# Gated recurrence, log-space gated cumulative sum and condition-adapted feed-forward layer

A Trainium2 kernel in Tile, and a series of changes to it. Each change is traced through the code, then its result is given.

The first part is a loop of `T + 1` = 257 steps under `tc.manual_schedule()`: TensorE forms gate products in the `p_0` and `p_1` PSUM tiles, ScalarE applies Sigmoid and Tanh, VectorE runs short scans and block transposes, and GpSimd adds the residual into `X2`. Side work is placed at fixed steps by the tables `transfers`, `products`, `moves`, `additions`, `sigmoids` and `sums`; it builds the per-row matrices in the DRAM tiles `adapted` and stores the gates of six of the eight time chunks in the DRAM tiles `waiting`. The second part runs `NG + 2` = 10 turns over the word list `TURN`, taking groups of four rows through late gates, logarithms, scans, exponentials and two products with the matrices in `matrices[row]`. Tile orders each access after the earlier conflicting accesses of the same tile and gives slots to tiles by tag; `after` adds some explicit waits.

## The inputs

The reference program's inputs, by name, type and shape:

~~~text
x: float32 [32, 256, 256]
cond_1024: float32 [32, 256]
L0_cond_W_z: float32 [256, 256]
L0_cond_U_z: float32 [256, 256]
L0_cond_C_z: float32 [256, 256]
L0_cond_b_z: float32 [256]
L0_cond_W_r: float32 [256, 256]
L0_cond_U_r: float32 [256, 256]
L0_cond_C_r: float32 [256, 256]
L0_cond_b_r: float32 [256]
L0_cond_W: float32 [256, 256]
L0_cond_U: float32 [256, 256]
L0_cond_C: float32 [256, 256]
L0_cond_b: float32 [256]
L1_cond_W: float32 [256, 512]
L1_cond_b: float32 [256]
L1_cond_alpha: float32 [256]
L2_cond_W_f: float32 [256, 256]
L2_cond_b_f: float32 [256]
L2_cond_W_i: float32 [256, 256]
L2_cond_b_i: float32 [256]
L2_cond_W_h: float32 [256, 256]
L2_cond_b_h: float32 [256]
L3_cond_base_up: float32 [256, 256]
L3_cond_base_down: float32 [256, 256]
L3_cond_ln_gamma: float32 [256]
L3_cond_ln_beta: float32 [256]
L3_cond_W1: float32 [256, 256]
L3_cond_bias1: float32 [256]
L3_cond_W2: float32 [256, 8192]
L3_cond_bias2: float32 [8192]
~~~

## The kernel

This version passes the check below.

~~~python
from contextlib import ExitStack
import concourse.bass as bass
import concourse.tile as tile
from concourse import mybir
from concourse.masks import make_identity
from concourse._compat import with_exitstack
FP = mybir.dt.float32
BF = mybir.dt.bfloat16
AF = mybir.ActivationFunctionType
ALU = mybir.AluOpType
AX = mybir.AxisListType
PSUM = bass.MemoryType.PSUM
P = 128
B = 32
T = 256
D = 256
NC = D // P
TB = 8
Q = 4
SQ = P // Q
S = D // Q
NB = T // TB
R = 8
GB = 4
NG = B // GB
CT = 32
CB = 8
NH = T // CT
NW_H = 6
EPS = 1e-8
VECS = ["l1_alpha", "b_f", "b_i", "b_c", "gamma", "beta", "bias1"]
@with_exitstack
def kernel_body(ctx: ExitStack, tc: tile.TileContext, a, out: bass.AP):
    nc = tc.nc
    const = ctx.enter_context(tc.tile_pool(name="const", bufs=1))
    big = ctx.enter_context(tc.tile_pool(name="big", bufs=1))
    def load_w(pool, name):
        w = pool.tile([P, NC, D], FP, name=f"w_{name}", tag=f"w_{name}")
        nc.sync.dma_start(out=w, in_=a[name].rearrange("(k p) e -> p k e", p=P))
        return w
    ident = const.tile([P, P], FP, name="ident")
    make_identity(nc, ident)
    anew = const.tile([P, NC, T], FP, name="anew")
    eps_ln = const.tile([P, 1], FP, name="eps_ln")
    eps_log = const.tile([P, 1], FP, name="eps_log")
    eps_sq = const.tile([P, 1], FP, name="eps_sq")
    condT = const.tile([P, NC, B], FP, name="condT")
    vecs = const.tile([P, len(VECS), NC], FP, name="vecs")
    def flat(x):
        return x.rearrange("p c b -> p (c b)")
    def vec(name, c):
        i = VECS.index(name)
        return vecs[:, i, c : c + 1]
    X2 = big.tile([P, NC, B, T], FP, name="X2")
    hyT = const.tile([P, NC, B], FP, name="hyT")
    dram = ctx.enter_context(tc.tile_pool(name="dram", bufs=1, space=bass.MemoryType.DRAM))
    w_ada = dram.tile([B, R * 4 * D], FP, name="w_ada")
    adapted = [dram.tile([GB, P, 2, NC * D], FP, name=f"adapted_{g}") for g in range(NG)]
    waiting = [dram.tile([P, 3, NC, NW_H, CB * CT], FP, name=f"gates_{q}") for q in range(B // CB)]
    w_f, w_i, w_n = (
        big.tile([P, NC, D], FP, name=f"w_{name}", tag=f"w_{name}")
        for name in ("W_f", "W_i", "W_c")
    )
    gu = ctx.enter_context(tc.tile_pool(name="gate_units", bufs=2))
    def load_gate_weights(w, name):
        nc.sync.dma_start(out=w, in_=a[name].rearrange("(k p) e -> p k e", p=P))
    def gate_product(ps, w, e, k, rows, h0, h1):
        nc.tensor.matmul(
            ps[:, 0 : (h1 - h0) * (rows.stop - rows.start) * CT].rearrange(
                "p (h b t) -> p h b t", h=h1 - h0, t=CT
            ),
            w[:, k, e * P : (e + 1) * P],
            X2[:, k, rows, h0 * CT : h1 * CT].rearrange("p b (h t) -> p h b t", t=CT),
            start=(k == 0),
            stop=(k == NC - 1),
        )
    def gate_unit(h, q, e, banks):
        t = {}
        def multiply(name, w, k):
            gate_product(banks[name], w, e, k, slice(q * CB, (q + 1) * CB), h, h + 1)
        def unit_tile(name):
            t[name] = gu.tile([P, CB * CT], FP, name=f"gate_{name}", tag=f"gate_{name}")
            return t[name]
        def sigmoid(name):
            nc.scalar.activation(
                unit_tile(name), banks[name], AF.Sigmoid, bias=vec("b_" + name, e)
            )
        def add_up():
            nc.vector.tensor_add(unit_tile("s"), t["f"], t["i"])
        def guard():
            nc.vector.scalar_tensor_tensor(
                unit_tile("g"), t["s"], EPS, t["f"], ALU.mult, ALU.add
            )
        def store(name):
            nc.sync.dma_start(out=waiting[q][:, "gsi".index(name), e, h], in_=t[name])
        return multiply, sigmoid, add_up, guard, store
    gi = ctx.enter_context(tc.tile_pool(name="gates_in", bufs=1))
    gated = {}
    def fetch_chunk(g, i, e):
        name = "gsi"[i]
        if e == 0:
            pool, bufs = (gp, 2) if i == 2 and g % 3 else (gi, 1)
            gated[name, g] = pool.tile(
                [P, NC, NH, GB * CT], FP, name=f"in_{name}", tag=f"in_{name}", bufs=bufs
            )
        q, half = divmod(g, CB // GB)
        cols = slice(half * GB * CT, (half + 1) * GB * CT)
        nc.sync.dma_start(out=gated[name, g][:, e, 0:NW_H], in_=waiting[q][:, i, e, :, cols])
    def fetch(g, i):
        for e in range(NC):
            fetch_chunk(g, i, e)
    am = ctx.enter_context(tc.tile_pool(name="matrices", bufs=4))
    matrices = {}
    def load_matrices(row, ms=slice(0, 2)):
        if ms.start == 0:
            matrices[row] = am.tile([P, 2 * NC * D], FP, name="wt", tag="wt").rearrange(
                "p (m c d) -> p m c d", m=2, d=D
            )
        nc.sync.dma_start(
            out=matrices[row][:, ms].rearrange("p m c d -> p m (c d)"),
            in_=adapted[row // GB][row % GB, :, ms],
        )
    with ExitStack() as rec:
        rw = rec.enter_context(tc.tile_pool(name="rec_w", bufs=1))
        xp = rec.enter_context(tc.tile_pool(name="rec_x", bufs=3))
        sp = rec.enter_context(tc.tile_pool(name="rec_s", bufs=6))
        ax = rec.enter_context(tc.tile_pool(name="aux", bufs=2))
        pa = rec.enter_context(tc.tile_pool(name="rec_pa", bufs=2, space=PSUM))
        ahead = ExitStack()
        ph_pool = ahead.enter_context(tc.tile_pool(name="ahead_ps", bufs=1, space=PSUM))
        U0, U1 = 2, 8
        U1_0 = 2
        CH = 256
        NW = R * 4 * D // (Q * CH)
        def four_banks(name):
            return px.tile([P, Q, 512], FP, name=name, tag="px")
        def chunk_tile(name):
            return [
                am.tile([P, Q * CH], FP, name=name, tag="wt").rearrange("p (j n) -> p j n", j=Q)
                for k in range(NC)
            ]
        def weights(name, g):
            w = rw.tile([P, NC, Q, g * S], FP, name=f"w_{name}", tag=f"w_{name}")
            return w, a[name].rearrange("(k p) j n -> p k j n", p=P)
        def load_wq(name, g):
            w, src = weights(name, g)
            nc.sync.dma_start(out=w, in_=src)
            return w
        xTs = {}
        def load_x(i):
            xTs[i] = xp.tile([P, NC, TB, B], FP, name=f"xT_{i}", tag="xT")
            nc.sync.dma_start(out=xTs[i], in_=a["xT"][:, i])
        transfers, products, moves, additions, sigmoids, sums = ({} for _ in range(6))
        def at(when, t, f, *args):
            when.setdefault(t, []).append((f, args))
        v, v2 = (rw.tile([P, Q, CH], FP, name=name) for name in ("v", "v2"))
        part, parts = (rw.tile([P, Q, CH], BF, name=name) for name in ("part", "parts"))
        def cast(dst, src, half):
            hs = slice(2 * half, 2 * half + 2)
            nc.vector.tensor_copy(dst[:, hs], src[:, hs])
        def rest(i, half):
            hs = slice(2 * half, 2 * half + 2)
            nc.vector.scalar_tensor_tensor(
                v2[:, hs], part[:, hs], masks[i], (v2 if i else v)[:, hs], ALU.mult, ALU.add
            )
        with tc.manual_schedule():
            nc.scalar.preload_act_table_set("sqrt_and_others")
            row = rw.tile([P, Q, CH], FP, name="row")
            nc.vector.memset(row, 0.0)
            first = rw.tile([P, B], FP, name="first")
            nc.gpsimd.memset(first, 0.0)
            nc.gpsimd.memset(first[0:1], 1.0)
            nc.gpsimd.memset(eps_ln, 1e-5)
            def load_row(src):
                nc.sync.dma_start(
                    out=row[0:1].rearrange("p j n -> p (j n)"), in_=src.partition_broadcast(1)
                )
            cond = rw.tile([B, D], FP, name="cond")
            nc.sync.dma_start(out=cond, in_=a["cond"])
            nc.sync.dma_start(out=condT, in_=a["condT"].rearrange("(k p) b -> p k b", p=P))
            nc.sync.dma_start(out=vecs, in_=a["vecs"])
            load_row(a["bias_rows"])
            w_c = [w[:, :, 0 : 3 * S] for w in chunk_tile("w_c")]
            for k in range(NC):
                nc.sync.dma_start(
                    out=w_c[k], in_=a["C_rzh"][k * P : (k + 1) * P]
                )
            w_1 = load_w(rw, "W1")
            load_x(0)
            w_x = load_wq("W_rzh", 3)
            w_urz = load_wq("U_rz", 2)
            w_uh = load_wq("U_h", 1)
            w_1z = load_wq("l1_Wz", 1)
            w_1h = load_wq("l1_Wh", 1)
            load_x(1)
            down = load_w(rw, "base_down")
            up = load_w(rw, "base_upT")
            masks = []
            for s in range(1, 3):
                mask = rw.tile([P, 1], FP, name=f"mask_{s}")
                nc.gpsimd.memset(mask, -1.0)
                nc.gpsimd.memset(mask[0 : s * B], 0.0)
                masks.append(mask)
            eye3f = rw.tile([P, B], FP, name="eye3f")
            for s in range(1, 3):
                nc.gpsimd.tensor_add(
                    eye3f,
                    ident[:, 0:B] if s == 1 else eye3f,
                    ident[:, s * B : (s + 1) * B],
                )
            eye3 = rw.tile([P, B], BF, name="eye3")
            nc.gpsimd.tensor_copy(eye3, eye3f)
            mu = rw.tile([B, 1], FP, name="mu")
            nc.vector.tensor_reduce(mu, cond, AX.X, ALU.add)
            nc.vector.tensor_scalar(mu, mu, 1.0 / D, None, ALU.mult)
            xc = rw.tile([B, D], FP, name="xc")
            nc.vector.tensor_scalar(xc, cond, mu, None, ALU.subtract)
            sq = rw.tile([B, D], FP, name="sq")
            nc.vector.tensor_mul(sq, xc, xc)
            var = rw.tile([B, 1], FP, name="var")
            nc.vector.tensor_reduce(var, sq, AX.X, ALU.add)
            sd = rw.tile([B, 1], FP, name="sd")
            nc.scalar.activation(sd, var, AF.Sqrt, bias=eps_ln[:B], scale=1.0 / D)
            nc.scalar.preload_act_table_set("gelu_and_others")
            rs = rw.tile([B, 1], FP, name="rs")
            nc.vector.reciprocal(rs, sd)
            nc.vector.tensor_scalar(xc, xc, rs, None, ALU.mult)
            leak = rw.tile([P, NC], FP, name="leak")
            i = VECS.index("l1_alpha")
            nc.gpsimd.tensor_scalar(leak, vecs[:, i], -1.0, 1.0, ALU.mult, ALU.add)
            def rows_into(ps, j0):
                for s in range(Q):
                    nc.tensor.matmul(
                        ps[s * B : (s + 1) * B],
                        first,
                        row[:, j0 : j0 + 2].rearrange("p j n -> p (j n)"),
                        start=True,
                        stop=False,
                        skip_group_check=True,
                        tile_position=(0, s * B),
                    )
            halves = [ph_pool.tile([P, 512], FP, name=f"pv_{half}") for half in range(2)]
            for half in range(2):
                rows_into(halves[half], 2 * half)
            pt, ph = (ph_pool.tile([P, NC, B], FP, name=name) for name in ("pt", "ph"))
            for k in range(NC):
                if k == 1:
                    for e in range(NC):
                        nc.tensor.transpose(pt[:, e], xc[:, e * P : (e + 1) * P], ident[:B, :B])
                for half, pv in enumerate(halves):
                    hs = slice(2 * half, 2 * half + 2)
                    for s in range(Q):
                        nc.tensor.matmul(
                            pv[s * B : (s + 1) * B].rearrange("p (j n) -> p j n", j=2)[
                                :, :, 0 : 3 * S
                            ],
                            condT[:, k, :],
                            w_c[k][:, hs, :],
                            start=False,
                            stop=False,
                            skip_group_check=True,
                            tile_position=(0, s * B),
                        )
            cT = rw.tile([P, NC, B], FP, name="cT")
            for k in range(NC):
                nc.vector.tensor_scalar(
                    cT[:, k], pt[:, k], vec("gamma", k), vec("beta", k), ALU.mult, ALU.add
                )
            for half, pv in enumerate(halves):
                hs = slice(2 * half, 2 * half + 2)
                nc.vector.tensor_copy(v[:, hs].rearrange("p j n -> p (j n)"), pv)
            cast(part, v, 0)
            cast(part, v, 1)
            rest(0, 0)
            for e in range(NC):
                for k in range(NC):
                    nc.tensor.matmul(
                        ph[:, e],
                        w_1[:, k, e * P : (e + 1) * P],
                        cT[:, k, :],
                        start=(k == 0),
                        stop=(k == NC - 1),
                    )
            for e in range(NC):
                nc.scalar.activation(hyT[:, e, :], ph[:, e], AF.Gelu, bias=vec("bias1", e))
            nc.scalar.preload_act_table_set("sigmoid_and_others")
            ahead.close()
        px = rec.enter_context(tc.tile_pool(name="aux_ps", bufs=1, space=PSUM))
        pg = px.tile([P, 2, CB * CT], FP, name="pg", tag="pg")
        for t, (f, *args) in (
            (1, (rest, 0, 1)),
            (2, (cast, part, v2, 0)),
            (3, (cast, part, v2, 1)),
            (4, (rest, 1, 0)),
            (5, (rest, 1, 1)),
            (6, (cast, parts, v2, 0)),
            (6, (cast, parts, v2, 1)),
        ):
            at(additions, t, f, *args)
        def piece(first, add, *args):
            t = max(first, piece.next)
            at(additions, t, add, *args)
            piece.next = t + 1
            return t
        piece.next = 0
        def ada_weights(n, t):
            c0 = n * Q * CH
            tiles = {}
            def load(k, half):
                if k == half == 0:
                    tiles["w2"] = chunk_tile("w2")
                hs = slice(2 * half, 2 * half + 2)
                at_col = c0 + 2 * half * CH
                nc.sync.dma_start(
                    out=tiles["w2"][k][:, hs],
                    in_=a["W2"][:, k, at_col : at_col + 2 * CH].rearrange(
                        "p (j n) -> p j n", j=2
                    ),
                )
            def load_bias():
                b2 = tiles["b2"] = ax.tile([P, CH], FP, name="b2", tag="b2")
                for j in range(Q):
                    nc.sync.dma_start(
                        out=b2[j * B : (j + 1) * B],
                        in_=a["bias2"][c0 + j * CH : c0 + (j + 1) * CH].partition_broadcast(B),
                    )
            def multiply(k):
                if k == 0:
                    tiles["pw"] = four_banks("pw")[:, 0, 0:CH]
                for j in range(Q):
                    done = nc.tensor.matmul(
                        tiles["pw"][j * B : (j + 1) * B],
                        hyT[:, k, :],
                        tiles["w2"][k][:, j, :],
                        start=(k == 0),
                        stop=(k == NC - 1),
                        skip_group_check=True,
                        tile_position=(0, j * B),
                    )
                return done
            def move():
                wn = tiles["wn"] = ax.tile([P, CH], FP, name="wn", tag="wn")
                nc.scalar.copy(wn, tiles["pw"])
            def add(half):
                wn, hs = tiles["wn"], bass.ts(half, CH // 2)
                return nc.gpsimd.tensor_add(wn[:, hs], wn[:, hs], tiles["b2"][:, hs])
            def store():
                for j in range(Q):
                    nc.sync.dma_start(
                        out=w_ada[:, c0 + j * CH : c0 + (j + 1) * CH],
                        in_=tiles["wn"][j * B : (j + 1) * B],
                    )
            for k in range(NC):
                for half in range(2):
                    at(transfers, t - 5 + 2 * k + half, load, k, half)
            at(transfers, t - 2, load_bias)
            for k in range(NC):
                at(products, t + k, multiply, k)
            at(moves, t + 2, move)
            for half in range(2):
                at(additions, t + 2 + half, add, half)
            at(transfers, t + 4, store)
        A1, B1, A2, B2 = range(4)
        CUTS = [slice(c * D // 5, (c + 1) * D // 5) for c in range(5)]
        wbs = {}
        def ada_rows(g):
            wb = wbs[g] = ax.tile([P, 4, D], FP, name="wb", tag="wb")
            for j in range(GB):
                nc.sync.dma_start(
                    out=wb[j * SQ : j * SQ + R],
                    in_=w_ada[g * GB + j].rearrange("(r s d) -> r s d", s=4, d=D),
                )
        def ada_matrix(g, m, c, t):
            left, right, base = ((A2, B2, down), (B1, A1, up))[m]
            pw = four_banks("pw")[:, :, 0:D]
            ws = {}
            def multiply():
                for j in range(GB):
                    rows = slice(j * SQ, j * SQ + R)
                    nc.tensor.matmul(
                        pw[:, j],
                        wbs[g][rows, left, c * P : (c + 1) * P],
                        wbs[g][rows, right, :],
                        start=True,
                        stop=True,
                        tile_position=(j * SQ, 0),
                    )
            def add(cut):
                if cut.start == 0:
                    ws[g] = ax.tile([P, GB, D], FP, name="wm", tag="wm")
                nc.vector.tensor_add(
                    ws[g][:, :, cut],
                    pw[:, :, cut],
                    base[:, c, cut].unsqueeze(1).to_broadcast([P, GB, cut.stop - cut.start]),
                )
            def store(j):
                nc.sync.dma_start(
                    out=adapted[g][j, :, m, c * D : (c + 1) * D], in_=ws[g][:, j]
                )
            at(products, t, multiply)
            for cut in CUTS:
                done = piece(t + 1, add, cut)
            for j in range(GB):
                at(transfers, done + 1 + j // 2, store, j)
            return done
        t = 5
        for n in range(NW):
            ada_weights(n, t)
            t += 4
        t += 4
        for g in range(NG):
            at(transfers, t - 3 if g == 0 else t - 8, ada_rows, g)
            for m in range(2):
                for c in range(NC):
                    t = 1 + ada_matrix(g, m, c, t)
        for i, (w, name) in enumerate(((w_f, "W_f"), (w_i, "W_i"), (w_n, "W_c"))):
            at(transfers, 26 + 2 * i, load_gate_weights, w, name)
        free = [t for t in range(CT + 3, T) if t not in products]
        free = sorted(free + list(range(T - 24, T - 4, 2)))
        stored = {}
        for h in range(NW_H):
            for q in range(B // CB):
                for e in range(NC):
                    while free[0] < (h + 1) * CT + 3:
                        free.pop(0)
                    multiply, sigmoid, add_up, guard, store = gate_unit(
                        h, q, e, {"f": pg[:, 0], "i": pg[:, 1]}
                    )
                    for name, w in (("f", w_f), ("i", w_i)):
                        for k in range(NC):
                            t = free.pop(0)
                            at(products, t, multiply, name, w, k)
                        at(sigmoids, t, sigmoid, name)
                    at(sums, t + 1, add_up)
                    at(sums, t + 2, guard)
                    for n, name in enumerate("isg"):
                        stored[q] = t + 2 + n // 2 + (n == 2)
                        at(transfers, stored[q], store, name)
        for n, (row, m) in enumerate((row, m) for row in range(GB) for m in range(2)):
            at(transfers, T - 48 + 2 * n, load_matrices, row, slice(m, m + 1))
        for n, (i, e) in enumerate((i, e) for i in (2, 0, 1) for e in range(NC)):
            at(transfers, min(stored[0] + 2 + 2 * n, T), fetch_chunk, 0, i, e)
        assert max(*transfers, *products, *moves, *additions, *sums) <= T
        def due(when, t):
            return [f(*args) for f, args in when.get(t, ())]
        def product(ps, cols, hT, w):
            for k in range(NC):
                for j in range(Q):
                    last = nc.tensor.matmul(
                        ps[j * B : (j + 1) * B, cols],
                        hT[:, k, :],
                        w[:, k, j, :],
                        start=False,
                        stop=False,
                        skip_group_check=True,
                        tile_position=(0, j * B),
                    )
            return last
        def after(later, earlier):
            tc.add_manual_dep(
                later.ins,
                earlier.ins.name,
                mybir.DependencyInfo(mybir.DependencyClass.Sync, mybir.DependencyReason.DATA),
                reason="a wait taken early",
            )
        def begin(tag, cols, steps, t):
            n = cols.stop - cols.start
            left, right = (ident[:, 0:B], v) if t < 8 else (eye3, parts)
            ps = pa.tile([P, 512], FP, name=f"p_{tag}", tag=f"p_{tag}", bufs=2 if tag == "0" else 1)
            for j in range(Q):
                nc.tensor.matmul(
                    ps[j * B : (j + 1) * B, 0 : steps * n].rearrange("p (u n) -> p u n", n=n),
                    left,
                    right[:, j, cols].unsqueeze(1).to_broadcast([P, steps, n]),
                    start=True,
                    stop=False,
                    skip_group_check=True,
                    tile_position=(0, j * B),
                )
            return ps
        def cols_0(t, first, last):
            at = t // 2 % U0 * 3 * S
            return slice(at + first * S, at + (last + 1) * S)
        def cols_1(s):
            u = s if s < U1_0 else (s - U1_0) % U1
            return slice(u * S, (u + 1) * S)
        def step_tile(name):
            return sp.tile([P, NC, B], FP, name=name, tag=name)
        others = [rw.tile([P, S, 2], FP, name=f"other_{i}") for i in range(4)]
        for other in others:
            nc.gpsimd.memset(other, 0.0)
        def pair_tile(name, bufs=3):
            return sp.tile([P, S, 2], FP, name=name, tag=name, bufs=bufs)
        def multiply_add(name, other, pairs, parts=1):
            done = pair_tile(name)
            for part in range(parts):
                ns = bass.ts(part, S // parts)
                nc.vector.tensor_tensor_scan(
                    *(x[:, ns].rearrange("p n u -> p (n u)") for x in (done, other, pairs)), 0.0,
                    ALU.mult, ALU.add,
                )
            return done[:, :, 1]
        def turned(name, src):
            dst = step_tile(name)
            for c in range(NC):
                nc.vector.transpose(dst[:, c], src[:, bass.ts(c, B)])
            return dst
        def by_chunk(x):
            return x.rearrange("p (c b) -> p c b", b=B)
        def by_halves(dst, src, function):
            for c in range(NC):
                nc.scalar.activation(dst[:, bass.ts(c, B)], src[:, bass.ts(c, B)], function)
        def x_of(t):
            return xTs[t // TB][:, :, t % TB, :]
        p_0, p_1, pairs1, h1s = {}, {}, {}, {}
        def project(t):
            if t // 2 % U0 == 0:
                ps = begin("0", slice(0, 3 * S), U0, t)
                for u in range(U0):
                    p_0[t + 2 * u] = ps
            return product(p_0[t], cols_0(t, 0, 2), x_of(t), w_x)
        def begin_1(s, steps):
            ps = begin("1", slice(3 * S, 4 * S), steps, s)
            for u in range(steps):
                p_1[s + u] = ps
        with tc.manual_schedule():
            h1T = condT
            project(0)
            late = None
            def finish_1():
                nonlocal h1T
                s, pre = late
                h1T = h1s[s] = step_tile("h1T")
                nc.scalar.activation(flat(h1T), pre, AF.Tanh)
            def residual(s):
                return nc.gpsimd.tensor_add(
                    X2[:, :, :, s], by_chunk(pairs1.pop(s)[:, :, 0]), h1s.pop(s)
                )
            for t in range(T + 1):
                s, run0, run1 = t - 1, t < T, t >= 1
                due(transfers, t)
                if run0 and t % TB == 0 and t // TB + 2 < NB:
                    load_x(t // TB + 2)
                if run0:
                    keep = pair_tile("keep")
                    z, kept = keep[:, :, 0], keep[:, :, 1]
                    if t > 0:
                        rz_done = product(p_0[t], cols_0(t, 0, 1), hT, w_urz)
                        r = sp.tile([P, S], FP, name="r", tag="r")
                        by_halves(r, p_0[t][:, cols_0(t, 0, 0)], AF.Sigmoid)
                    else:
                        nc.gpsimd.memset(kept, 0.0)
                    z_done = nc.scalar.activation(z, p_0[t][:, cols_0(t, 1, 1)], AF.Sigmoid)
                if late is not None:
                    finish_1()
                    late = None
                due(moves, t)
                due(products, t)
                if run1:
                    if s == 0:
                        begin_1(0, U1_0)
                    done = product(p_1[s], cols_1(s), by_chunk(pairs1[s][:, :, 0]), w_1z)
                    if run0:
                        after(done, z_done)
                rh_done = kept_done = None
                if run0 and t > 0:
                    rh = sp.tile([P, S], FP, name="rh", tag="rh")
                    for c in range(NC):
                        cs = bass.ts(c, B)
                        rh_done = nc.vector.tensor_mul(rh[:, cs], r[:, cs], h[:, cs])
                    rhT = turned("rhT", rh)
                    product(p_0[t], cols_0(t, 2, 2), rhT, w_uh)
                    kept_done = nc.vector.scalar_tensor_tensor(
                        kept, z, 1.0, h, ALU.subtract, ALU.mult, reverse0=True
                    )
                    after(kept_done, rz_done)
                if t >= 3:
                    done = residual(t - 3)
                    if rh_done is not None:
                        after(done, rh_done)
                for done in due(additions, t):
                    if done is not None:
                        after(done, kept_done)
                due(sums, t)
                if run1:
                    product(p_1[s], cols_1(s), h1T, w_1h)
                if run0:
                    other = others[t % 2]
                    by_halves(other[:, :, 1], p_0[t][:, cols_0(t, 2, 2)], AF.Tanh)
                    h = multiply_add("h", other, keep, NC)
                    hT = turned("hT", h)
                    pairs1[t] = pair_tile("pairs1", 6)
                    nc.gpsimd.tensor_add(by_chunk(pairs1[t][:, :, 0]), x_of(t), hT)
                    if t + 1 < T:
                        project(t + 1)
                if run1:
                    gt = sp.tile([P, S], FP, name="gt", tag="gt")
                    nc.scalar.activation(gt, p_1[s][:, cols_1(s)], AF.Sigmoid)
                    for c in range(NC):
                        nc.scalar.activation(
                            by_chunk(pairs1[s][:, :, 1])[:, c], h1T[:, c], AF.Copy,
                            scale=leak[:, c : c + 1],
                        )
                    if t % U1 == U1_0 and run0:
                        begin_1(t, min(U1, T - t))
                    due(sigmoids, t)
                    other = others[2 + t % 2]
                    nc.vector.transpose(other[:, :, 1], gt)
                    late = s, multiply_add("pre", other, pairs1[s])
            finish_1()
            for s in (T - 2, T - 1):
                residual(s)
    nc.gpsimd.memset(anew, 1.0)
    nc.gpsimd.memset(anew[:, :, 0:1], 0.0)
    nc.gpsimd.memset(eps_log, EPS)
    nc.gpsimd.memset(eps_sq, EPS * EPS)
    gp = ctx.enter_context(tc.tile_pool(name="cum_g", bufs=2))
    ap = ctx.enter_context(tc.tile_pool(name="ad", bufs=4))
    pp = ctx.enter_context(tc.tile_pool(name="cum_ps", bufs=2, space=PSUM))
    def group_tile(name, bufs=None, cols=T):
        return gp.tile([P, GB, NC, cols], FP, name=name, tag=name, bufs=bufs)
    fs, ss, ccs, ws, pcs, parts_f = {}, {}, {}, {}, {}, {}
    mids, ys = {}, {}
    LATE = slice(NW_H, NH)
    def late_gates(g, e):
        ps = pp.tile([P, 2, 256], FP, name="ps_g", tag="ps_g")
        for gate, w in enumerate((w_f, w_i)):
            for k in range(NC):
                gate_product(ps[:, gate], w, e, k, slice(g * GB, (g + 1) * GB), NW_H, NH)
        dst = parts_f[g, e] = gu.tile([P, 256], FP, name="gate_f", tag="gate_f")
        nc.scalar.activation(dst, ps[:, 0], AF.Sigmoid, bias=vec("b_f", e))
        nc.scalar.activation(late(g, "i", e), ps[:, 1], AF.Sigmoid, bias=vec("b_i", e))
    def late(g, name, e):
        return gated[name, g][:, e, LATE].rearrange("p h n -> p (h n)")
    def late_sum(g, e):
        return nc.vector.tensor_add(late(g, "s", e), parts_f[g, e], late(g, "i", e))
    def late_guard(g, e):
        return nc.vector.scalar_tensor_tensor(
            late(g, "g", e), late(g, "s", e), EPS, parts_f.pop((g, e)), ALU.mult, ALU.add
        )
    def candidate(g, u):
        r, e = divmod(u, NC)
        b0 = g * GB + r * 2
        ps = pp.tile([P, 512], FP, name="ps_c", tag="ps_c")
        pcs[g, u] = ps.rearrange("p (h n) -> p h n", h=NH)
        for k in range(NC):
            gate_product(ps, w_n, e, k, slice(b0, b0 + 2), 0, NH)
    def weigh(g, u):
        r, e = divmod(u, NC)
        m = gated["i", g][:, e, :, r * 2 * CT : (r + 1) * 2 * CT]
        return nc.vector.scalar_tensor_tensor(
            m, pcs.pop((g, u)), vec("b_c", e), m, ALU.add, ALU.mult
        )
    def logs(g, q):
        if g not in fs:
            fs[g], ss[g] = group_tile("f", 1), group_tile("s", 1)
        for name, dst, eps in (("g", fs[g], eps_sq), ("s", ss[g], eps_log)):
            nc.scalar.activation(
                dst[:, 2 * q : 2 * q + 2].rearrange("p b e (h t) -> p (e h) b t", t=CT),
                gated[name, g].rearrange("p e h (b t) -> p (e h) b t", t=CT)[
                    :, :, 2 * q : 2 * q + 2
                ],
                AF.Ln,
                bias=eps,
            )
    def sum_logs(g, b, e):
        if g not in ccs:
            ccs[g], ws[g] = group_tile("cc", cols=T + 1), group_tile("w")
            nc.gpsimd.memset(ccs[g][:, :, :, 0:1], 0.0)
        return nc.vector.tensor_tensor_scan(
            ccs[g][:, b, e, 1 : T + 1], fs[g][:, b, e], ss[g][:, b, e], 0.0,
            ALU.add, ALU.subtract,
        )
    def exponents(g, b):
        return nc.vector.tensor_add(ws[g][:, b], ccs[g][:, b, :, 0:T], ss[g][:, b])
    def exps(g, b):
        for e in range(NC):
            w, cc = ws[g][:, b, e], ccs[g][:, b, e]
            nc.scalar.activation(w, w, AF.Exp, bias=cc[:, T : T + 1], scale=-1.0)
        cc = ccs[g][:, b, :, 1 : T + 1]
        nc.scalar.activation(cc, cc, AF.Exp)
    def scale_new(g, b):
        w = ws[g][:, b].rearrange("p e (h t) -> p (e h) t", t=CT)
        m = gated["i", g].rearrange("p e h n -> p (e h) n")[:, :, b * CT : (b + 1) * CT]
        return nc.vector.tensor_mul(w, m, w)
    def sum_new(g, b):
        w = flat(ws[g][:, b])
        return nc.vector.tensor_tensor_scan(w, flat(anew), w, 0.0, ALU.mult, ALU.add)
    def add_first(g, b, e):
        row, w = g * GB + b, ws[g][:, b, e]
        return nc.vector.scalar_tensor_tensor(
            w, ccs[g][:, b, e, 1 : T + 1], condT[:, e, row : row + 1], w, ALU.mult, ALU.add
        )
    def add_hidden(g, b):
        x = X2[:, :, g * GB + b, :]
        after(nc.gpsimd.tensor_add(x, x, ws[g][:, b]), on_vector)
    def times(row, m, src):
        ps = pp.tile([P, NC, T], FP, name="ps_l3", tag="ps_l3", bufs=4)
        for e in range(NC):
            for k in range(NC):
                nc.tensor.matmul(
                    ps[:, e, :],
                    matrices[row][:, m, k, e * P : (e + 1) * P],
                    src[:, k, :],
                    start=(k == 0),
                    stop=(k == NC - 1),
                )
        return ps
    def middle(g, b):
        row = g * GB + b
        ps = times(row, 0, X2[:, :, row, :])
        mids[row] = ap.tile([P, NC, T], FP, name="mid", tag="mid", bufs=5)
        nc.scalar.activation(mids[row], ps, AF.Gelu)
    def last(g, b):
        row = g * GB + b
        ys[row] = times(row, 1, mids.pop(row))
    def finish(g, b):
        row = g * GB + b
        y = ap.tile([P, NC, T], FP, name="y", tag="y")
        done = nc.vector.tensor_add(y, ys.pop(row), X2[:, :, row, :])
        nc.sync.dma_start(out=out[:, row], in_=y)
        if row + GB < B:
            load_matrices(row + GB)
        return done
    STAGES = {
        "lf": (late_gates, 0), "ls": (late_sum, 0), "lg": (late_guard, 0),
        "c": (candidate, 0), "m": (weigh, 0), "ln": (logs, 0), "in": (fetch, -1),
        "sum": (sum_logs, 1), "w": (exponents, 1), "exp": (exps, 1),
        "new": (scale_new, 2), "cum": (sum_new, 2), "h0": (add_first, 2), "x": (add_hidden, 2),
        "mid": (middle, 2), "last": (last, 2), "y": (finish, 2),
    }
    TURN = """
        lf:0 new:2 new:3 cum:2 sum:0.0 mid:1 in:2 mid:0 sum:1.0 cum:3 h0:2.0 lf:1 sum:0.1
        sum:3.1 last:1 sum:1.1 sum:3.0 w:1 exp:1 h0:3.1 h0:2.1 w:0 ls:0 h0:3.0 ls:1 c:0
        sum:2.0 w:3 lg:0 lg:1 x:2 m:0 y:1 x:3 exp:0 last:0 c:1 m:1 exp:3 c:3 y:0 mid:2 mid:3
        new:1 sum:2.1 new:0 w:2 cum:0 cum:1 c:2 h0:0.1 h0:0.0 exp:2 ln:1 h0:1.1 h0:1.0 ln:0
        last:2 x:1 m:3 last:3 y:2 in:1 x:0 m:2 in:0 y:3
    """
    with tc.manual_schedule():
        tables, on_vector = False, None
        for turn in range(NG + 2):
            for word in TURN.split():
                name, place = word.split(":")
                f, ago = STAGES[name]
                args = [int(n) for n in place.split(".")]
                if name in ("new", "cum", "h0", "x") and args[0] < 2:
                    ago -= 1
                g = turn - ago
                if not 0 <= g < NG:
                    continue
                if name in ("exp", "ln"):
                    if not tables:
                        nc.scalar.preload_act_table_set("natural_log_exp_and_others")
                    tables = True
                elif name in ("lf", "mid"):
                    tables = False
                on_vector = f(g, *args) or on_vector
def _laid_out(v):
    import numpy as np
    v = {k: np.asarray(x) for k, x in v.items()}
    packed = [
        v["L1_cond_alpha"], v["L2_cond_b_f"], v["L2_cond_b_i"], v["L2_cond_b_h"],
        v["L3_cond_ln_gamma"], v["L3_cond_ln_beta"], v["L3_cond_bias1"],
    ]
    w1 = v["L1_cond_W"].T
    w2 = v["L3_cond_W2"].reshape(NC, P, 4, D, R).transpose(1, 0, 4, 2, 3)
    def quarters(*ws):
        cut = [w.reshape(*w.shape[:-1], NC, Q, SQ) for w in ws]
        x = np.stack(cut, axis=-4)
        x = np.moveaxis(x, -2, -4)
        return x.reshape(*x.shape[:-4], Q, len(ws) * S)
    named = {
        "xT": v["x"].reshape(B, NB, TB, NC, P).transpose(4, 1, 3, 2, 0),
        "cond": v["cond_1024"],
        "condT": v["cond_1024"].T,
        "vecs": np.stack(packed).reshape(len(VECS), NC, P).transpose(2, 0, 1),
        "C_rzh": quarters(v["L0_cond_C_r"], v["L0_cond_C_z"], v["L0_cond_C"]),
        "W_rzh": quarters(v["L0_cond_W_r"], v["L0_cond_W_z"], v["L0_cond_W"]),
        "U_rz": quarters(v["L0_cond_U_r"], v["L0_cond_U_z"]),
        "U_h": quarters(v["L0_cond_U"]),
        "l1_Wz": quarters(w1[D:]), "l1_Wh": quarters(w1[:D]),
        "bias_rows": quarters(
            v["L0_cond_b_r"], v["L0_cond_b_z"], v["L0_cond_b"], v["L1_cond_b"]
        ).reshape(-1),
        "W_f": v["L2_cond_W_f"].T, "W_i": v["L2_cond_W_i"].T, "W_c": v["L2_cond_W_h"].T,
        "base_down": v["L3_cond_base_down"], "base_upT": v["L3_cond_base_up"].T,
        "W1": v["L3_cond_W1"],
        "W2": w2.reshape(P, NC, R * 4 * D),
        "bias2": v["L3_cond_bias2"].reshape(4, D, R).transpose(2, 0, 1).reshape(-1),
    }
    return {k: np.ascontiguousarray(x) for k, x in named.items()}
def kernel(**inputs):
    import numpy as np
    import concourse.bacc as bacc
    from concourse.bass_utils import run_bass_kernel_spmd
    nc = bacc.Bacc("TRN2", target_bir_lowering=False, num_devices=1)
    arrays, args = {}, {}
    for name, x in _laid_out(inputs).items():
        arrays[f"in_{name}_dram"] = x
        args[name] = nc.dram_tensor(
            f"in_{name}_dram", x.shape, mybir.dt.from_np(x.dtype), kind="ExternalInput"
        ).ap()
    out = nc.dram_tensor("out_0_dram", (P, B, NC, T), FP, kind="ExternalOutput").ap()
    with tile.TileContext(nc) as tc:
        kernel_body(tc, args, out)
    r = run_bass_kernel_spmd(nc, [arrays], core_ids=[0])
    y = np.asarray(r.results[0]["out_0_dram"]).reshape(P, B, NC, T)
    return np.ascontiguousarray(y.transpose(1, 3, 2, 0)).reshape(B, T, D)
~~~

## The check

Each version is built for the chip and then run in the instruction-level simulator with its race detector on. The run must end, and the outputs must be finite and agree with the reference within bounds. A version can fail by a data race (a PSUM bank conflict among them), a semaphore race, a deadlock, NaN or inf, wrong values, a read of memory that it has not written, or a refusal by the build. The simulator fills memory that was never written with NaN and refuses most reads of bytes that still belong to an earlier tile. Tile gives a tile its slot at its first write; tiles of one tag take their slots in the order in which the code first writes them, while other ready work may be reordered; a deadlock over slots is found when the kernel is built.

## Change 1, to the kernel above

~~~diff
--- before.py
+++ after.py
@@ -111,14 +111,13 @@
             fetch_chunk(g, i, e)
     am = ctx.enter_context(tc.tile_pool(name="matrices", bufs=4))
     matrices = {}
-    def load_matrices(row, ms=slice(0, 2)):
-        if ms.start == 0:
+    def load_matrix(row, m):
+        if m == 0:
             matrices[row] = am.tile([P, 2 * NC * D], FP, name="wt", tag="wt").rearrange(
                 "p (m c d) -> p m c d", m=2, d=D
             )
         nc.sync.dma_start(
-            out=matrices[row][:, ms].rearrange("p m c d -> p m (c d)"),
-            in_=adapted[row // GB][row % GB, :, ms],
+            out=flat(matrices[row][:, m]), in_=adapted[row // GB][row % GB, :, m]
         )
     with ExitStack() as rec:
         rw = rec.enter_context(tc.tile_pool(name="rec_w", bufs=1))
@@ -437,9 +436,10 @@
                         stored[q] = t + 2 + n // 2 + (n == 2)
                         at(transfers, stored[q], store, name)
         for n, (row, m) in enumerate((row, m) for row in range(GB) for m in range(2)):
-            at(transfers, T - 48 + 2 * n, load_matrices, row, slice(m, m + 1))
+            at(transfers, T - 48 + 2 * n, load_matrix, row, m)
         for n, (i, e) in enumerate((i, e) for i in (2, 0, 1) for e in range(NC)):
             at(transfers, min(stored[0] + 2 + 2 * n, T), fetch_chunk, 0, i, e)
+        print("STORED", stored)
         assert max(*transfers, *products, *moves, *additions, *sums) <= T
         def due(when, t):
             return [f(*args) for f, args in when.get(t, ())]
@@ -694,6 +694,9 @@
     def add_hidden(g, b):
         x = X2[:, :, g * GB + b, :]
         after(nc.gpsimd.tensor_add(x, x, ws[g][:, b]), on_vector)
+    def load_matrices(row):
+        for m in range(2):
+            load_matrix(row, m)
     def times(row, m, src):
         ps = pp.tile([P, NC, T], FP, name="ps_l3", tag="ps_l3", bufs=4)
         for e in range(NC):
~~~

The change replaces the sliced `load_matrices` with a per-half `load_matrix(row, m)`, redefines `load_matrices(row)` later as two such transfers, and prints `stored`. Two things are to be checked: whether the `m == 0` transfer issued from `finish` writes a `wt` slot whose earlier matrix has had its last read, and whether `flat(matrices[row][:, m])` matches `adapted[row // GB][row % GB, :, m]` element for element.

`finish` runs for the word `y`. In `TURN`, `mid:1` and `last:1` stand before `y:1`, and for rows 0, 2 and 3 both words likewise stand before their `y`. Those two words make the only `times` calls on `matrices[row]`. Rows 0 to 3 fill the four `wt` slots of `am` at steps 208 to 222, long after the last `W2` tile is read at step 34.

Each `finish(g, b)` with `row + GB < B` then opens one tile, for `row + GB`, when the tile of `row` has no reader left in the code. Tile makes the `m == 0` transfer wait for those reads, and the `m == 1` transfer writes the other half of the same tile.

`matrices[row][:, m]` is `[P, NC, D]`, and `flat` joins c and d into 512 columns, c * 256 + d. `adapted[row // GB][row % GB, :, m]` is `[P, NC * D]`, stored at `c * D : (c + 1) * D`, so column matches column. `load_matrices` is defined before `finish` first runs, and `print` emits no instruction.

Verdict: it passes the check.

Result: the version passed the check.

## Change 2, to the kernel above

~~~diff
--- before.py
+++ after.py
@@ -547,7 +547,7 @@
                     if t > 0:
                         rz_done = product(p_0[t], cols_0(t, 0, 1), hT, w_urz)
                         r = sp.tile([P, S], FP, name="r", tag="r")
-                        by_halves(r, p_0[t][:, cols_0(t, 0, 0)], AF.Sigmoid)
+                        nc.scalar.activation(r, p_0[t][:, cols_0(t, 0, 0)], AF.Sigmoid)
                     else:
                         nc.gpsimd.memset(kept, 0.0)
                     z_done = nc.scalar.activation(z, p_0[t][:, cols_0(t, 1, 1)], AF.Sigmoid)
@@ -586,7 +586,7 @@
                     product(p_1[s], cols_1(s), h1T, w_1h)
                 if run0:
                     other = others[t % 2]
-                    by_halves(other[:, :, 1], p_0[t][:, cols_0(t, 2, 2)], AF.Tanh)
+                    nc.scalar.activation(other[:, :, 1], p_0[t][:, cols_0(t, 2, 2)], AF.Tanh)
                     h = multiply_add("h", other, keep, NC)
                     hT = turned("hT", h)
                     pairs1[t] = pair_tile("pairs1", 6)
~~~

The change replaces the two half-width `by_halves` activations, the Sigmoid into `r` and the Tanh into `other[:, :, 1]`, with one full-width activation each. Two things are to be checked: whether each single activation covers the same columns of `p_0[t]` and the same destination elements as the two halves, and whether the per-chunk readers, `rh` and the scans in `multiply_add`, are ordered after the whole write.

`by_halves` loops c over 0 and 1 with `bass.ts(c, B)`, so its two calls cover columns 0 to 31 and 32 to 63. `S` is 64, `cols_0(t, 0, 0)` and `cols_0(t, 2, 2)` are each 64 columns wide, `r` is `[P, 64]`, and `other[:, :, 1]` is 64 elements at step 2. One activation therefore maps the same 64 sources to the same 64 destinations. The zeros in `other[:, :, 0]` stay untouched.

Both `rh` products read `r`, and both scans of `multiply_add` read `other`, on VectorE after a ScalarE write. Tile tracks that read-after-write, so the first chunk now waits for the whole activation.

No wait turns back on itself. The Sigmoid needs the `w_urz` product and what TensorE wrote to that tile before it; for t > 0 the Tanh needs the `w_uh` product, which needs `rhT`. `others[t % 2]` was last read by the scans of step t - 2, and `r` has six slots. `project(t + 1)` writes the other `p_0` tile, because steps of unlike parity never share one.

Verdict: it passes the check.

Result: the version passed the check.

## Change 3, on top of change 1

This one passes the check and is taken as given; a later change starts from it.

~~~diff
--- before.py
+++ after.py
@@ -113,9 +113,7 @@
     matrices = {}
     def load_matrix(row, m):
         if m == 0:
-            matrices[row] = am.tile([P, 2 * NC * D], FP, name="wt", tag="wt").rearrange(
-                "p (m c d) -> p m c d", m=2, d=D
-            )
+            matrices[row] = am.tile([P, 2, NC, D], FP, name="wt", tag="wt")
         nc.sync.dma_start(
             out=flat(matrices[row][:, m]), in_=adapted[row // GB][row % GB, :, m]
         )
~~~

## Change 4, on top of change 1

~~~diff
--- before.py
+++ after.py
@@ -433,13 +433,11 @@
                     at(sums, t + 1, add_up)
                     at(sums, t + 2, guard)
                     for n, name in enumerate("isg"):
-                        stored[q] = t + 2 + n // 2 + (n == 2)
-                        at(transfers, stored[q], store, name)
+                        at(transfers, t + 2 + n // 2 + (n == 2), store, name)
+        for n, (i, e) in enumerate((i, e) for i in (2, 0, 1) for e in range(NC)):
+            at(transfers, T - 40 + 2 * n, fetch_chunk, 0, i, e)
         for n, (row, m) in enumerate((row, m) for row in range(GB) for m in range(2)):
-            at(transfers, T - 48 + 2 * n, load_matrix, row, m)
-        for n, (i, e) in enumerate((i, e) for i in (2, 0, 1) for e in range(NC)):
-            at(transfers, min(stored[0] + 2 + 2 * n, T), fetch_chunk, 0, i, e)
-        print("STORED", stored)
+            at(transfers, T - 28 + 2 * n, load_matrix, row, m)
         assert max(*transfers, *products, *moves, *additions, *sums) <= T
         def due(when, t):
             return [f(*args) for f, args in when.get(t, ())]
~~~

The change starts group 0's `fetch_chunk` transfers at the fixed step `T - 40`, moves the `load_matrix` transfers to start at `T - 28`, and drops the bookkeeping in `stored`. Two things are to be checked: whether the `load_matrix` transfers find `adapted[0]` written and `wt` slots free, and whether every `store` into the parts of `waiting[0]` that a `fetch_chunk` reads is issued before it.

`load_matrix` now runs at steps 228 to 242. The four `ada_matrix` calls of group 0 multiply at steps 41, 47, 53 and 59, and the last `store` into `adapted[0]` is at step 66. The last `W2` tile in a `wt` slot is read at step 34. This place holds.

Each `fetch_chunk` reads `waiting[q][:, i, e, :, cols]` for all six values of h, at steps 216, 218, up to 226. Each h needs 8 units of 4 product steps, 32 in all, taken from `free`; the `ada_matrix` products remove every sixth step from 41 to 227. So h = 4 ends at step 225 and h = 5 begins at 226. For q = 0 its e = 0 unit multiplies at 226, 228, 229 and 230, storing i and s at 232 and g at 234; e = 1 stores at 235 and 237.

The fetch at 216 therefore precedes any store of h = 5, and Tile has no earlier write to wait for. One sixth of its 128 x 6 x 128 elements was never written and reads as NaN. A chip would fetch whatever the DRAM held.

Verdict: it produces NaN or inf.

Result: the version produced NaN or inf.

~~~text
NonfiniteError: gates_0_85 has 16384 nan elements, 16.666666666666664%
~~~

## Change 5, on top of change 3

~~~diff
--- before.py
+++ after.py
@@ -132,10 +132,7 @@
         def four_banks(name):
             return px.tile([P, Q, 512], FP, name=name, tag="px")
         def chunk_tile(name):
-            return [
-                am.tile([P, Q * CH], FP, name=name, tag="wt").rearrange("p (j n) -> p j n", j=Q)
-                for k in range(NC)
-            ]
+            return ax.tile([P, NC, Q, CH], FP, name=name, tag="w2")
         def weights(name, g):
             w = rw.tile([P, NC, Q, g * S], FP, name=f"w_{name}", tag=f"w_{name}")
             return w, a[name].rearrange("(k p) j n -> p k j n", p=P)
@@ -177,10 +174,10 @@
             nc.sync.dma_start(out=condT, in_=a["condT"].rearrange("(k p) b -> p k b", p=P))
             nc.sync.dma_start(out=vecs, in_=a["vecs"])
             load_row(a["bias_rows"])
-            w_c = [w[:, :, 0 : 3 * S] for w in chunk_tile("w_c")]
+            w_c = chunk_tile("w_c")[:, :, :, 0 : 3 * S]
             for k in range(NC):
                 nc.sync.dma_start(
-                    out=w_c[k], in_=a["C_rzh"][k * P : (k + 1) * P]
+                    out=w_c[:, k], in_=a["C_rzh"][k * P : (k + 1) * P]
                 )
             w_1 = load_w(rw, "W1")
             load_x(0)
@@ -252,7 +249,7 @@
                                 :, :, 0 : 3 * S
                             ],
                             condT[:, k, :],
-                            w_c[k][:, hs, :],
+                            w_c[:, k, hs, :],
                             start=False,
                             stop=False,
                             skip_group_check=True,
@@ -309,7 +306,7 @@
                 hs = slice(2 * half, 2 * half + 2)
                 at_col = c0 + 2 * half * CH
                 nc.sync.dma_start(
-                    out=tiles["w2"][k][:, hs],
+                    out=tiles["w2"][:, k, hs],
                     in_=a["W2"][:, k, at_col : at_col + 2 * CH].rearrange(
                         "p (j n) -> p j n", j=2
                     ),
@@ -328,7 +325,7 @@
                     done = nc.tensor.matmul(
                         tiles["pw"][j * B : (j + 1) * B],
                         hyT[:, k, :],
-                        tiles["w2"][k][:, j, :],
+                        tiles["w2"][:, k, j, :],
                         start=(k == 0),
                         stop=(k == NC - 1),
                         skip_group_check=True,
~~~

The change makes `chunk_tile` return one `w2` tile from `ax` in place of two `wt` tiles from `am`, and reindexes its users. Two things are to be checked: whether SBUF holds the two `w2` slots beside `am` and the other pools open during the recurrence, and whether each new `w2` tile is first written only after the slot's earlier tile has had its last read by `multiply` or the `w_c` matmuls.

`ax` is opened as `aux` with `bufs=2`. Its tags were `b2` and `wn` at 1 KiB and `wb` and `wm` at 4 KiB, which makes 20 KiB in two slots each. The new `w2` tile is 2 * 4 * 256 * 4 bytes = 8 KiB, so two slots add 16 and `aux` needs 36 KiB.

Open beside it are `const` about 3.2 KiB, `big` 70, `gate_units` 8, `gates_in` 24, `rec_w` about 43.8, `rec_x` 6 and `rec_s` 16.5. `am` still takes 16, because `load_matrix` keeps its `wt` tag at four 4 KiB slots. The sum is about 187.4 KiB. Of the roughly 208 KiB usable by the Trainium skill's SBUF page, about 20.5 remain, and 36 does not fit.

The turnover of slots would have been orderly. A chunk multiplied at t and t + 1 is loaded from t - 5, and the chunk two before it has its last read at t - 7; `w_c` is last read before the loop. The build never reaches that point, since `aux` cannot be placed.

Verdict: the build refuses it.

Result: the version was refused by the build.

~~~text
ValueError: Not enough space for pool "aux" with 36 kb per partition, max_allocated=0 in MemoryType.SB. There was 20.40625 kb per partition left
  Pool allocated at kernel.py:124
  line 803, in kernel: kernel_body(tc, args, out)
~~~
